# A change to a kernel

A Trainium2 kernel in raw Bass. Each change is traced through the code before it is run; then its result is given, and at the end why.

## The inputs

From the reference program:

~~~python
kernel_name = 'mk_adj_ffn_d2_adj_r2_c61b6f'
~~~

The reference program's inputs, by name, type and shape:

~~~text
x: float32 [128, 64, 128]
adj: float32 [128, 64, 64]
L0_gnn_epsilon: float32 []
L0_gnn_W1: float32 [128, 512]
L0_gnn_b1: float32 [512]
L0_gnn_rms_weight: float32 [512]
L0_gnn_W2: float32 [512, 128]
L0_gnn_b2: float32 [128]
L0_ffn_W1: float32 [128, 512]
L0_ffn_b1: float32 [512]
L0_ffn_Wg: float32 [512, 8]
L0_ffn_bg: float32 [8]
L0_ffn_Wd: float32 [8, 512, 128]
L0_ffn_bd: float32 [8, 128]
L1_gnn_W: float32 [128, 128]
L1_gnn_b: float32 [128]
L1_ffn_Wr: float32 [128, 8]
L1_ffn_br: float32 [8]
L1_ffn_W1: float32 [8, 128, 256]
L1_ffn_b1: float32 [8, 256]
L1_ffn_W2: float32 [8, 256, 128]
L1_ffn_b2: float32 [8, 128]
L1_ffn_gamma: float32 [128]
L1_ffn_beta: float32 [128]
~~~

## The kernel

This version passes the check below. Parts that the changes do not touch are left out, as marked.

~~~python
from contextlib import ExitStack
import concourse.bass as bass
from concourse import mybir
F32 = mybir.dt.float32
F16 = mybir.dt.float16
I32 = mybir.dt.int32
U32 = mybir.dt.uint32
ALU = mybir.AluOpType
ACT = mybir.ActivationFunctionType
AX = mybir.AxisListType
P = 128
GRAPHS, NODES, D = 128, 64, 128
HID = 512
EXPERTS = 8
FF = 256
TOKENS = GRAPHS * NODES
TILES = TOKENS // P
PER = 4
GROUPS = TILES // PER
WIDE = PER * P
CH = HID // P
# ... lines 22 to 28 stand in the diff
RMS_EPS = 1e-6
CAPACITY = float(-(-TOKENS * 5 // (4 * EXPERTS)))
BATCHES = (TILES + EXPERTS + PER - 1) // PER
# ... lines 32 to 34 left out
REGION = EXPERTS * STRIDE + (BLOCKS - TILES) * P
class Group:
    LIMIT = GROUPS
    def __init__(self, i, off):
        self.i, self.off = i, off
        self.parity = off % 2
        self.half = i + off // 2
        self.n = i * 2 + off
    def plus(self, k):
        return type(self)(self.i, self.off + k)
    def live(self):
        return not isinstance(self.n, int) or 0 <= self.n < self.LIMIT
    def tile(self, t):
        return self.n * PER + t
# ... lines 49 to 52 left out
def reached(eng, sem, count):
    if not isinstance(count, int) or count > 0:
        eng.wait_ge(sem, count)
def over_groups(eng, body, lead, tail, kind=Group, ahead=1):
    pairs = (kind.LIMIT - lead - ahead) // 2
    for n in range(lead):
        body(kind(0, n))
    with eng.Fori(0, pairs) as i:
        body(kind(i, lead))
        body(kind(i, lead + 1))
    for n in range(lead + 2 * pairs, kind.LIMIT + tail):
        body(kind(0, n))
def build(nc, x_in, adj_in, eps_in, gw1_in, gb1_in, rms_in, gw2_in, gb2_in, fw1_in, fb1_in, wg_in,
# ... lines 66 to 72 left out
    class Carve:
        def __init__(self, tensor):
            self.tensor, self.at = tensor, 0
        def take(self, *shape, dt=F32):
            n = 1
            for s in shape:
                n *= s
            words = n if dt == F32 else n // 2
            v = self.tensor[:, self.at:self.at + words]
            self.at += words
            if dt == F16:
                v = v.bitcast(F16)
            if len(shape) == 2:
                v = v.rearrange("p (a b) -> p a b", b=shape[1])
            if len(shape) == 3:
                v = v.rearrange("p (a b c) -> p a b c", b=shape[1], c=shape[2])
            return v
    with ctx:
        X = sb("X", [P, TILES, D])
        XN3 = sb("XN3", [P, TILES, D])
        ROWS_IN = nc.dram_tensor("rows_in", (REGION, D), F32)
# ... lines 94 to 98 left out
        FW1 = [sb(f"FW1{s}", [P, HID], F16) for s in "HL"]
        NWT = [sb(f"NWT{s}", [P, D], F16) for s in "HL"]
        PIECE = 512
        L1_PIECE = EXPERTS
        PIECES = L1_PIECE + EXPERTS
        WEXP = sb("WEXP", [P, PIECES, 2 * PIECE + D], F16)
        W1_AT, W2_AT = (0, PIECE), (FF, PIECE + FF)
# ... lines 106 to 112 stand in the diff
            n_rows += n
        BROW = sb("BROW", [2, n_rows], F16)
        ROWS_A = row_at["nb"]
        ROWSCALE = sb("ROWSCALE", [2, 1])
        def brow(k, a, n):
            return BROW[0:2, row_at[k] + a:row_at[k] + a + n]
        IDENT = sb("IDENT", [P, P])
# ... lines 120 to 122 left out
        ONES16 = sb("ONES16", [P, P], F16)
        BEFORE16 = sb("BEFORE16", [P, P], F16)
# ... lines 125 to 128 left out
        POS = sb("POS", [P, TILES], U32)
# ... lines 130 to 132 left out
        RIOTA = sb("RIOTA", [P, EXPERTS])
# ... lines 134 to 137 left out
        FB1 = sb("FB1", [P, CH])
        FB1R = sb("FB1R", [CH, P])
        BGB = sb("BGB", [P, EXPERTS])
# ... lines 141 to 152 left out
        WORK = sb("WORK", [P, WORK_WORDS])
        PS = ctx.enter_context(nc.psum_tensor("PS", [P, 8, 512], F32))
# ... lines 155 to 157 left out
        S_GW2 = near.take(CH, D)
        late = Carve(SLOT3[:])
        S_FW1 = late.take(HID)
# ... lines 161 to 171 stand in the diff
        A_GH = [a2.take(WIDE, dt=F16) for _ in range(2)]
        A_GL = [a2.take(WIDE, dt=F16) for _ in range(2)]
        A_SS = [a2.take(1) for _ in range(2)]
# ... lines 175 to 179 left out
        A_RSTD = [a2.take(PER) for _ in range(2)]
        hidden_at = a2.at
        A_H = [a2.take(HID) for _ in range(4)]
# ... lines 183 to 217 stand in the diff
        PROB_SUM = b.take(TILES, 1)
        s_x = Carve(XN3[:, :, :].rearrange("p a b -> p (a b)"))
# ... lines 220 to 223 left out
        S_HL = [s_x.take(CH, WIDE, dt=F16) for _ in range(2)]
        assert s_x.at <= TILES * D
# ... lines 226 to 232 stand in the diff
        C_Y = [c.take(PER, D) for _ in range(2)]
        C_XN = c.take(PER, D)
# ... lines 235 to 252 left out
        D_NB = d.take(PER)
# ... lines 254 to 265 left out
        w_near, w_late = sem("weights_near"), sem("weights_late")
# ... lines 267 to 269 left out
        prep_hi, prep_done, transposed = sem("weights_hi_ready"), sem("weights_ready"), sem("weights_transposed")
        piece_scaled, piece_lo = sem("piece_scaled"), sem("piece_lo_ready")
        load = [sem("load_even"), sem("load_odd")]
        store = [sem("store_even"), sem("store_odd")]
        A = {k: sem("A_" + k) for k in (
            "mv", "veps", "rstd", "xn", "xn_hi", "xn_lo",
            "offd", "deg", "dis",
            "adjT", "adj_hi", "adj_lo",
            "agg", "agg_hi", "agg_lo",
            "h", "sq", "seps", "rs", "norm",
            "silu", "hT", "hT_hi", "hT_lo",
            "y", "x1")}
        B = {k: sem("B_" + k) for k in (
            "mv", "veps", "rstd", "nb", "xn", "xT", "xT_hi", "xT_lo",
            "h", "gelu", "logits", "lg", "step", "onehot", "rank", "pos")}
        zeroed, scattered, cleared = sem("B_zeroed"), sem("B_scattered"), sem("B_cleared")
        T = {k: sem("T_" + k) for k in ("ends", "tails", "step", "numbers", "rows", "table", "places", "z", "exp", "prob")}
        S = {k: sem("S_" + k) for k in (
            "xT", "xT_hi", "xT_lo", "h", "gelu", "h_hi", "h_lo", "y", "out")}
# ... lines 289 to 319 left out
        def _(sp):
# ... lines 321 to 335 left out
            def late_weights():
                sp.wait_ge(buffers_clear, 3)
                for dst, src in ((S_FW1, fw1_in), (S_WG, wg_in.rearrange("(c p) e -> p c e", p=P)), (S_NW, nw_in),
                                 (FB1R[:], fb1_in.rearrange("(c p) -> c p", p=P)), (BGB[:], bg_in.partition_broadcast(P)),
                                 (BR[:], br_in.partition_broadcast(P)), (GAMMA[:], gamma_in.partition_broadcast(P)),
                                 (BETA[:], beta_in.partition_broadcast(P)), (WR[:], wr_in),
# ... lines 342 to 350 stand in the diff
            def l1_expert_weights():
                sp.dma_start(S_EXP[:, L1_PIECE:, 0:FF], ew1_in.rearrange("e d f -> d e f")).then_inc(w_experts_l1, 16)
# ... lines 353 to 356 left out
            sp.wait_ge(zeroed, 1)
# ... lines 358 to 374 left out
            def s_load(q):
                rows = block_numbers(q, 1, REGION // P - 1)
# ... lines 377 to 414 left out
        def _(pool):
# ... lines 416 to 447 left out
            def ln_power(g, k, sems):
                power(NORM[k]["rs"], NORM[k]["ve"], sems["veps"], g.n + 1, sems["rstd"], PER)
            def a_rstd(g):
                power(A_RSTD[g.parity], A_VE[g.parity], A["veps"], g.n + 1, A["rstd"], PER)
            def a_offd(g):
                pool.wait_ge(load[g.parity], g.half * 48 + 48)
                reached(pool, A["deg"], g.n)
                nc.gpsimd.tensor_tensor(A_OFF, A_ADJ[g.parity], NOTI[:, :].unsqueeze(1).broadcast_to([P, PER, P]), ALU.mult).then_inc(A["offd"], 1)
            def a_xlo(g):
                j = g.parity
                pool.wait_ge(A["xn_hi"], g.n + 1)
                pool.wait_ge(A["xn"], g.n + 1)
                reached(pool, A["agg"], g.n - 1)
                nc.gpsimd.tensor_tensor(A_XL[j], A_XN[j], A_XH[j], ALU.subtract).then_inc(A["xn_lo"], 1)
# ... lines 462 to 467 stand in the diff
                        n = g.tile(t)
                        power(A_RS[t % 2], A_SE[t % 2], A["seps"], n + 1, A["rs"], 1)
# ... lines 470 to 483 stand in the diff
                                        ALU.subtract).then_inc(piece_lo, 1)
            a_offd(Group(0, 0))
            a_rstd(Group(0, 0))
# ... lines 487 to 505 stand in the diff
                    n = g.tile(t)
                    nc.gpsimd.indirect_dma_start(out=C_Y[g.parity][:, t], out_offset=None, in_=ROWS_OUT[:, :],
                                                 in_offset=bass.IndirectOffsetOnAxis(ap=POS[:, n:n + 1], axis=0)).then_inc(gathered[g.parity], 16)
# ... lines 509 to 542 left out
        def _(act):
# ... lines 544 to 558 left out
            def late_rows_hi():
                nc.scalar.activation(M_ROWB, S_ROWB, ACT.Copy, scale=ROWSCALE[:, 0:1]).then_inc(prep_hi, 1)
                nc.scalar.activation(EBIAS[:], S_EB, ACT.Copy, scale=SCALE).then_inc(prep_hi, 1)
# ... lines 562 to 567 left out
            def adj_hi(g):
                act.wait_ge(A["adjT"], g.n + 1)
                nc.scalar.activation(ADJH[:, bass.ds(g.n * PER, PER), :], PS[:, 0, :].rearrange("p (a b) -> p a b", b=P), ACT.Copy).then_inc(A["adj_hi"], 1)
            def xn_hi(g):
                act.wait_ge(A["xn"], g.n + 1)
                reached(act, A["agg"], g.n - 1)
                nc.scalar.activation(A_XH[g.parity], A_XN[g.parity], ACT.Copy).then_inc(A["xn_hi"], 1)
# ... lines 575 to 581 stand in the diff
                        n = g.tile(t)
                        act.wait_ge(A["h"], n + 1)
                        reached(act, A["rs"], n - 1)
                        reached(act, A["sq"], n - 1)
                        nc.scalar.activation(A_JUNK[t % 2], PS[:, 2 + t % 2, :], ACT.Square, scale=UNSCALE * HID ** -0.5,
                                             accum_out=A_SS[t % 2]).then_inc(A["sq"], 1)
                    if t == 0 and g.plus(1).live():
                        adj_hi(g.plus(1))
                    g1, t1 = behind(g, t, 1)
                    g2, t2 = behind(g, t, 2)
                    if g2.live():
                        n = g2.tile(t2)
                        act.wait_ge(A["hT"], n + 1)
                        reached(act, A["y"], n - 1)
                        nc.scalar.activation(A_HH[t2 % 2], PS[:, 4 + t2 % 2, :].rearrange("p (a b) -> p a b", b=P), ACT.Copy).then_inc(A["hT_hi"], 1)
                    if t == 0 and g.plus(1).live():
                        xn_hi(g.plus(1))
                    if t == 1 and g.plus(-1).live():
                        piece(g.plus(-1))
                    if g1.live():
                        n = g1.tile(t1)
                        act.wait_ge(A["norm"], n + 1)
# ... lines 604 to 652 stand in the diff
                act.wait_ge(S["xT"], q.n + 1)
                reached(act, S["h"], (q.n - 1) * CH)
                nc.scalar.activation(S_XH[q.parity], PS[:, 0, :], ACT.Copy).then_inc(S["xT_hi"], 1)
            def s_gelu(q, c):
                act.wait_ge(S["h"], q.n * CH + c + 1)
                reached(act, S["h_lo"], q.n * CH - CH + c + 1)
                nc.scalar.activation(S_H[:, c], PS[:, 1 + c, :], ACT.Gelu, bias=FB1[:, c:c + 1], scale=UNSCALE).then_inc(S["gelu"], 1)
# ... lines 660 to 710 left out
            def d_norm(g):
# ... lines 712 to 715 left out
                for t in range(PER):
                    last = nc.scalar.activation(D_NORM[g.parity][:, t], PS[:, 4 + g.parity, t * D:(t + 1) * D], ACT.Identity,
                                                bias=D_NB[:, t:t + 1], scale=NORM["D"]["rs"][:, t:t + 1])
# ... lines 719 to 732 left out
        def _(dve):
            def split_rows(dst, staged, masked):
                return nc.vector.scalar_tensor_tensor(dst, staged, SCALE, masked, ALU.mult, ALU.subtract)
            def near_lo():
# ... lines 737 to 742 left out
                nc.vector.tensor_tensor(EPSL[:], EPSI, EPSH[:], ALU.subtract).then_inc(prep_done, 1)
                dve.wait_ge(prep_hi, 1)
                split_rows(BROW[:, 0:ROWS_A], S_ROWA, M_ROWA)
                for n, (dst, src) in enumerate(((GW1, S_GW1), (GW2, S_GW2))):
                    dve.wait_ge(prep_hi, n + 2)
                    nc.vector.scalar_tensor_tensor(dst[1][:], src, SCALE, dst[0][:], ALU.mult, ALU.subtract).then_inc(prep_done, 1)
            def late_lo():
# ... lines 750 to 766 stand in the diff
                dve.drain()
                for t in range(PER):
                    last = nc.vector.bn_aggr(mv[:, t], st[:, t])
                last.then_inc(s_mv, 1)
                dve.wait_ge(s_mv, at)
                nc.vector.tensor_scalar(ve, mv[:, :, 1], LN_EPS, None, ALU.add).then_inc(s_ve, 1)
# ... lines 773 to 778 left out
            def ln_stats(g, k, sems):
                statistics(x_tile(g), NORM[k]["st"], NORM[k]["mv"], NORM[k]["ve"], sems["mv"], sems["veps"], g.n + 1)
            def ln_shift(k, at, sems):
                dve.wait_ge(sems["rstd"], at)
                nc.vector.scalar_tensor_tensor(NORM[k]["nb"], NORM[k]["mv"][:, :, 0], -1.0, NORM[k]["rs"], ALU.mult, ALU.mult).then_inc(sems["nb"], 1)
            def a_stats(g):
                dve.wait_ge(load[g.parity], g.half * 48 + 48)
                statistics(x_tile(g), A_STATS[g.parity], A_MV[g.parity], A_VE[g.parity], A["mv"], A["veps"], g.n + 1)
# ... lines 787 to 791 left out
                normalise(lambda t: A_XN[j][:, t], x_tile(g), A_MV[j], A_RSTD[j], A["xn"])
            def a_deg(g):
                dve.wait_ge(A["offd"], g.n + 1)
                nc.vector.tensor_reduce(DEG[:, bass.ds(g.n * PER, PER)], A_OFF, AX.X, ALU.add).then_inc(A["deg"], 1)
            def a_adjlo(g):
                dve.wait_ge(A["adj_hi"], g.n + 1)
                s = bass.ds(g.n * PER, PER)
                nc.vector.tensor_tensor(ADJL[:, s, :], PS[:, 0, :].rearrange("p (a b) -> p a b", b=P), ADJH[:, s, :], ALU.subtract).then_inc(A["adj_lo"], 1)
# ... lines 800 to 806 stand in the diff
                    g1, t1 = behind(g, t, 1)
# ... lines 808 to 813 stand in the diff
                        reached(dve, A["hT"], n - 3)
                        nc.vector.scalar_tensor_tensor(A_H[t1], PS[:, 2 + t1 % 2, :], A_RS[t1 % 2][:, 0:1], RMSW[:],
                                                       ALU.mult, ALU.mult).then_inc(A["norm"], 1)
                    if t == 2 and g.plus(2).live():
                        a_stats(g.plus(2))
                    if g.live():
                        dve.wait_ge(A["sq"], g.tile(t) + 1)
                        nc.vector.tensor_scalar(A_SE[t % 2], A_SS[t % 2], RMS_EPS, None, ALU.add).then_inc(A["seps"], 1)
                    if t == 3 and up.live():
                        a_agglo(up)
                    if t == 1 and up.live():
                        a_adjlo(up)
                    if g2.live():
                        n = g2.tile(t2)
                        dve.wait_ge(A["hT_hi"], n + 1)
                        reached(dve, A["y"], n - 1)
# ... lines 830 to 849 stand in the diff
            dve.wait_ge(const_done, 1)
            nc.vector.tensor_scalar(HALVES[:, 0:1], LANE[:], float(NODES), None, ALU.is_lt)
            nc.vector.tensor_scalar(HALVES[:, 1:2], LANE[:], float(NODES), None, ALU.is_ge)
            nc.vector.tensor_scalar(ROWSCALE[:], IDENT[0:2, 1:2], SCALE, None, ALU.mult).then_inc(row_scale, 1)
            a_adjlo(g0)
            a_xn(g0)
            a_deg(g0)
# ... lines 857 to 921 stand in the diff
                ins.then_inc(T["step"], 1)
                dve.wait_ge(T["step"], step[0])
# ... lines 924 to 964 left out
                nc.vector.tensor_tensor(S_XL[q.parity], PS[:, 0, :], S_XH[q.parity], ALU.subtract).then_inc(S["xT_lo"], 1)
# ... lines 966 to 1001 left out
                nc.vector.tensor_tensor(C_XL, PS[:, 0, :], C_XH, ALU.subtract).then_inc(C["xT_lo"], 1)
# ... lines 1003 to 1023 left out
                nc.vector.tensor_tensor(ADJL[:, s, :], PS[:, 1, :].rearrange("p (a b) -> p a b", b=P), ADJH[:, s, :], ALU.subtract).then_inc(E["xT_lo"], 1)
# ... lines 1025 to 1117 left out
                nc.vector.scalar_tensor_tensor(D_NB, NORM["D"]["mv"][:, :, 0], -1.0, NORM["D"]["rs"], ALU.mult, ALU.mult).then_inc(DD["nb"], 1)
# ... lines 1119 to 1121 left out
            def d_body(g):
                for t in range(PER):
                    g2, t2 = behind(g, t, 2)
                    a2, ta2 = behind(g, t, -2)
# ... lines 1126 to 1141 left out
        def _(pe):
            pe.wait_ge(const_done, 1)
            def product(dst, lhs, rhs, start=True, stop=True):
                nc.tensor.matmul(dst, lhs[0], rhs[0], start=start, stop=False)
                nc.tensor.matmul(dst, lhs[0], rhs[1], start=False, stop=False)
# ... lines 1147 to 1153 stand in the diff
            def a_aggregate(g):
# ... lines 1155 to 1163 stand in the diff
                    product(dst, lhs, adj, stop=False)
                    last = product(dst, lhs, (EPSH[:], EPSL[:]), start=False)
# ... lines 1166 to 1187 stand in the diff
                        nc.tensor.matmul(dst, ONE2[:], brow("gb1", 0, HID), start=True, stop=False)
                        product(dst, (A_GH[g.parity][:, s], A_GL[g.parity][:, s]), (GW1[0][:], GW1[1][:]), start=False).then_inc(A["h"], 1)
                    if t == 0 and up.live():
                        a_transpose(up)
                    if g2.live():
                        n = g2.tile(t2)
                        pe.wait_ge(A["silu"], n + 1)
                        reached(pe, A["hT_lo"], n - 1)
                        for c in range(CH):
                            last = nc.tensor.transpose(PS[:, 4 + t2 % 2, c * P:(c + 1) * P], A_H[t2][:, c * P:(c + 1) * P], IDENT[:])
                        last.then_inc(A["hT"], 1)
                    if g3.live():
# ... lines 1200 to 1267 stand in the diff
            nc.tensor.matmul(PS[:, 6, 0:2 * P], ONES[:], T_DIAG.rearrange("p a b -> p (a b)"), start=True, stop=True).then_inc(T["rows"], 1)
            def s_transpose(q):
# ... lines 1270 to 1289 left out
            def s_body(q):
                up = q.plus(1)
# ... lines 1292 to 1318 left out
                    nc.tensor.matmul(dst, ONE2[:], brow("nb", 0, D), start=True, stop=False)
# ... lines 1320 to 1349 left out
            nc.tensor.matmul(PS[:, 0, 0:EXPERTS], MEANT[:], WR[:], start=True, stop=True).then_inc(R["logits"], 1)
# ... lines 1351 to 1355 left out
            nc.tensor.matmul(PS[:, 2, 0:TOPK * P], ONES[:], R_DIAG[:, 0:TOPK].rearrange("p a b -> p (a b)"), start=True, stop=True).then_inc(R["rows"], 1)
            pe.wait_ge(R["diagonal"], 2)
            nc.tensor.matmul(PS[:, 5, 0:TOPK * P], ONES[:], R_DIAG[:, TOPK:].rearrange("p a b -> p (a b)"), start=True, stop=True).then_inc(R["rows"], 1)
# ... lines 1359 to 1426 left out
~~~

## The check

Each version is built for the chip and then run in the instruction-level simulator with its race detector on. The run must end, and the outputs must be finite and agree with the reference within bounds. A version can fail by a data race, a semaphore race, a deadlock, NaN or inf, wrong values, a read of memory that it has not written, or a refusal by the build. The simulator fills memory that was never written with NaN and refuses most reads of bytes that still belong to an earlier tile. The race detector takes semaphore waits and drains, with what follows from them, as order. Queue order serves between TensorE's matmuls and transposes, except in the row-tile case below; on another engine it does not order a compute instruction's write after an earlier compute instruction's read, whatever the distance. It also counts as data races, when nothing orders them, two engines on one PSUM bank and 32-partition quadrant, reads included; two matmuls from different row tiles of one tiling mode into one bank and quadrant; and two Pool instructions in which different Q7 cores both read or both write the same 16 partitions, the cores being counted from each operand's start partition. A wait on an engine's compute instruction covers its earlier compute instructions. Most reads of SBUF or PSUM bytes last written under another tensor's name are refused, padding included.

## Change 1, to the kernel above

~~~diff
--- before.py
+++ after.py
@@ -22,7 +22,8 @@
 FCH = FF // P
 TOPK = 2
 LO_ROW = 32
-WORK_WORDS = 11520
+WORK_WORDS = 12032
+LAG = 5
 SCALE = 64.0
 UNSCALE = 1.0 / SCALE
 LN_EPS = 1e-5
@@ -106,7 +107,7 @@
         assert PIECES == GROUPS and PIECE == 2 * FF == WIDE
         EBIAS = sb("EBIAS", [P, FF + D], F16)
         CHOSEN = sb("CHOSEN", [P, TILES, 2 * TOPK], F16)
-        ROWS = dict(gb1=HID, gb2=D, nb=D, bd=EXPERTS * D)
+        ROWS = dict(gb1=HID, gb2=D, nb=D)
         row_at, n_rows = {}, 0
         for k, n in ROWS.items():
             row_at[k] = n_rows
@@ -161,11 +162,30 @@
         S_WG = late.take(CH, EXPERTS)
         S_NW = late.take(D)
         S_EB = late.take(FF + D)
+        b = Carve(WORK[:, :])
+        NORM = {"B": dict(st=b.take(PER, 6), mv=b.take(PER, 2), ve=b.take(PER), rs=b.take(PER), nb=b.take(PER))}
+        B_XH = b.take(WIDE, dt=F16)
+        B_XL = b.take(WIDE, dt=F16)
+        rows_at = b.at
+        B_H = b.take(CH, WIDE)
+        LOGITS = b.take(TILES, EXPERTS)
+        LOGIT_MAX = b.take(PER, 1)
+        FIRST = b.take(PER, 1)
+        MARK = b.take(PER, EXPERTS)
+        PLACE = b.take(PER, EXPERTS)
+        ONEHOT = [b.take(PER + 1, EXPERTS, dt=F16) for _ in range(2)]
+        PLACES = b.take(TILES)
+        ZERO = b.take(D)
+        AFTER_B = b.at
+        late_rows = Carve(WORK[:, rows_at:])
+        n_late = D + EXPERTS * D
+        S_ROWB = late_rows.take(n_late)[0:2, :]
+        M_ROWB = late_rows.take(n_late, dt=F16)[0:2, :]
         WORK_A = WORK_WORDS - 3 * WIDE
         a = Carve(WORK[:, WORK_A:])
         A_ADJ = [a.take(PER, P) for _ in range(2)]
         A_OFF = a.take(PER, P)
-        a2 = Carve(WORK[:, 0:WORK_A])
+        a2 = Carve(WORK[:, AFTER_B:WORK_A])
         A_XN = [a2.take(PER, D) for _ in range(2)]
         A_XH = [a2.take(PER, D, dt=F16) for _ in range(2)]
         A_XL = [a2.take(PER, D, dt=F16) for _ in range(2)]
@@ -183,35 +203,21 @@
         A_HH = [a2.take(CH, P, dt=F16) for _ in range(2)]
         A_HL = [a2.take(CH, P, dt=F16) for _ in range(2)]
         A_JUNK = [a2.take(HID, dt=F16) for _ in range(2)]
-        rows = Carve(WORK[:, hidden_at:])
+        rows = Carve(WORK[:, AFTER_B + hidden_at:])
         S_ROWA = rows.take(ROWS_A)[0:2, :]
         M_ROWA = rows.take(ROWS_A, dt=F16)[0:2, :]
         EPSI = rows.take(P)
-        S_ROWB = a2.take(n_rows - ROWS_A)[0:2, :]
-        M_ROWB = a2.take(n_rows - ROWS_A, dt=F16)[0:2, :]
-        assert a2.at <= WORK_A
-        b = Carve(WORK[:, :])
-        NORM = {"B": dict(st=b.take(PER, 6), mv=b.take(PER, 2), ve=b.take(PER), rs=b.take(PER), nb=b.take(PER))}
-        B_XH = b.take(WIDE, dt=F16)
-        B_XL = b.take(WIDE, dt=F16)
-        B_H = b.take(CH, WIDE)
-        LOGITS = b.take(TILES, EXPERTS)
-        LOGIT_MAX = b.take(PER, 1)
-        FIRST = b.take(PER, 1)
-        MARK = b.take(PER, EXPERTS)
-        PLACE = b.take(PER, EXPERTS)
-        ONEHOT = [b.take(PER + 1, EXPERTS, dt=F16) for _ in range(2)]
+        assert AFTER_B + a2.at <= WORK_A
+        b = Carve(WORK[:, AFTER_B:])
         T_COUNT, T_BLOCKS, T_MASK = b.take(EXPERTS), b.take(EXPERTS), b.take(EXPERTS)
         T_FULL = b.take(EXPERTS, ROWS_OF)
         T_SUM = [b.take(2 * EXPERTS) for _ in range(2)]
         T_NUMBERS = b.take(2)
         T_BEFORE = b.take(1)
         T_DIAG = b.take(2, P)
-        PLACES = b.take(TILES)
         T_MOVE = b.take(EXPERTS)
         T_OVER = b.take(TILES, EXPERTS)
         T_PLACE = b.take(TILES)
-        ZERO = b.take(D)
         PROB_MAX = b.take(TILES, 1)
         PROB_Z = b.take(TILES, EXPERTS)
         PROB_E = b.take(TILES, EXPERTS)
@@ -226,7 +232,7 @@
         S_XH = [b.take(WIDE, dt=F16) for _ in range(2)]
         S_XL = [b.take(WIDE, dt=F16) for _ in range(2)]
         S_W = [b.take(2 * PIECE + D, dt=F16) for _ in range(PER)]
-        assert b.at <= WORK_WORDS
+        assert AFTER_B + b.at <= WORK_WORDS
         c = Carve(WORK[:, :])
         for k in ("C", "E"):
             NORM[k] = dict(st=c.take(PER, 6), mv=c.take(PER, 2), ve=c.take(PER), rs=c.take(PER), nb=c.take(PER))
@@ -342,9 +348,8 @@
                                  (S_EB[0:EXPERTS, 0:FF], eb1_in), (S_EB[0:EXPERTS, FF:FF + D], eb2_in),
                                  (S_EB[LO_ROW:LO_ROW + EXPERTS, 0:FF], eb1_in), (S_EB[LO_ROW:LO_ROW + EXPERTS, FF:FF + D], eb2_in)):
                     sp.dma_start(dst, src).then_inc(w_late, 16)
-                for name, src in (("nb", nb_in), ("bd", bd_in.rearrange("e d -> (e d)"))):
-                    at = row_at[name] - ROWS_A
-                    sp.dma_start(S_ROWB[:, at:at + ROWS[name]], src.partition_broadcast(2)).then_inc(w_late, 16)
+                for at, n, src in ((0, D, nb_in), (D, EXPERTS * D, bd_in.rearrange("e d -> (e d)"))):
+                    sp.dma_start(S_ROWB[:, at:at + n], src.partition_broadcast(2)).then_inc(w_late, 16)
                 for c in range(CH):
                     sp.dma_start(S_EXP[:, 0:EXPERTS, c * D:(c + 1) * D],
                                  wd_in.rearrange("e (c p) d -> c p e d", p=P)[c]).then_inc(w_experts_l0, 16)
@@ -462,6 +467,11 @@
             def a_deg(g):
                 pool.wait_ge(A["deg"], g.n + 1)
                 nc.gpsimd.tensor_tensor(DIS[:, bass.ds(g.n * PER, PER)], DEG[:, bass.ds(g.n * PER, PER)], NEGH[:, 0:PER], ALU.pow).then_inc(A["dis"], 1)
+            def b_scatter(g, t):
+                pool.wait_ge(B["pos"], g.n + 1)
+                n = g.tile(t)
+                nc.gpsimd.indirect_dma_start(out=ROWS_IN[:, :], out_offset=bass.IndirectOffsetOnAxis(ap=POS[:, n:n + 1], axis=0),
+                                             in_=XN3[:, n, :], in_offset=None).then_inc(scattered, 16)
             def a_body(g):
                 for t in range(PER):
                     if g.live():
@@ -470,14 +480,16 @@
                     if t == 0 and g.plus(1).live():
                         a_xlo(g.plus(1))
                         a_offd(g.plus(1))
+                    if t == 1 and g.plus(-2).live():
+                        ln_power(g.plus(-2), "B", B)
                     if t == 2 and g.plus(2).live():
                         a_rstd(g.plus(2))
                     if t == 3 and g.plus(1).live():
                         a_deg(g.plus(1))
-                    if isinstance(g.n, int) and g.n == GROUPS and t == 0:
-                        ln_power(Group(0, 0), "B", B)
                     if t == 1 and g.plus(-1).live():
                         piece_lo_part(g.plus(-1))
+                    if g.plus(-LAG).live():
+                        b_scatter(g.plus(-LAG), t)
             def piece_lo_part(g):
                 pool.wait_ge(piece_scaled, g.n + 1)
                 nc.gpsimd.tensor_tensor(WEXP[:, bass.ds(g.n, 1), PIECE:2 * PIECE], S_EXP[:, bass.ds(g.n, 1), :], WEXP[:, bass.ds(g.n, 1), 0:PIECE],
@@ -487,19 +499,8 @@
             a_xlo(Group(0, 0))
             a_deg(Group(0, 0))
             a_rstd(Group(0, 1))
-            over_groups(pool, a_body, 2, 1)
-            def b_scatter(g):
-                pool.wait_ge(B["pos"], g.n + 1)
-                for t in range(PER):
-                    n = g.tile(t)
-                    nc.gpsimd.indirect_dma_start(out=ROWS_IN[:, :], out_offset=bass.IndirectOffsetOnAxis(ap=POS[:, n:n + 1], axis=0),
-                                                 in_=XN3[:, n, :], in_offset=None).then_inc(scattered, 16)
-            for n in range(1, 3):
-                ln_power(Group(0, n), "B", B)
-            for n in range(GROUPS):
-                if n + 3 < GROUPS:
-                    ln_power(Group(0, n + 3), "B", B)
-                b_scatter(Group(0, n))
+            for n in range(GROUPS + LAG):
+                a_body(Group(0, n))
             def c_gather(g):
                 reached(pool, C["x2"], g.n - 1)
                 for t in range(PER):
@@ -575,7 +576,25 @@
             def agg_hi(g):
                 act.wait_ge(A["agg"], g.n + 1)
                 reached(act, A["h"], g.tile(-4))
-                nc.scalar.activation(A_GH[g.parity], PS[:, 1, :], ACT.Copy).then_inc(A["agg_hi"], 1)
+                nc.scalar.activation(A_GH[g.parity], PS[:, 0, :], ACT.Copy).then_inc(A["agg_hi"], 1)
+            def ln_normalise(dst, src, k, at, sems):
+                act.wait_ge(sems["nb"], at)
+                for t in range(PER):
+                    last = nc.scalar.activation(dst(t), src(t), ACT.Identity, bias=NORM[k]["nb"][:, t:t + 1], scale=NORM[k]["rs"][:, t:t + 1])
+                last.then_inc(sems["xn"], 1)
+            def tile_of(tensor, g):
+                return lambda t: tensor[:, bass.ds(g.n * PER + t, 1), :].rearrange("p a b -> p (a b)")
+            def b_norm(g):
+                act.wait_ge(piece_lo, g.n + 1)
+                ln_normalise(tile_of(XN3, g), tile_of(X, g), "B", g.n + 1, B)
+            def b_x_hi(g):
+                act.wait_ge(B["xT"], g.n + 1)
+                reached(act, B["h"], g.n * CH)
+                nc.scalar.activation(B_XH, PS[:, 7, :], ACT.Copy).then_inc(B["xT_hi"], 1)
+            def b_gelu(g, c):
+                act.wait_ge(B["h"], g.n * CH + c + 1)
+                reached(act, B["logits"], g.n)
+                nc.scalar.activation(B_H[:, c], PS[:, 1, :], ACT.Gelu, bias=FB1[:, c:c + 1], scale=UNSCALE).then_inc(B["gelu"], 1)
             def a_body(g):
                 for t in range(PER):
                     if g.live():
@@ -604,49 +623,24 @@
                         nc.scalar.activation(A_H[t1], A_H[t1], ACT.Silu).then_inc(A["silu"], 1)
                     if t == 2 and g.plus(1).live():
                         agg_hi(g.plus(1))
-                if isinstance(g.n, int) and g.n == GROUPS - 1:
+                    if t == 2 and g.plus(-2).live():
+                        b_norm(g.plus(-2))
+                    if t == 0 and g.plus(-4).live():
+                        b_gelu(g.plus(-4), CH - 1)
+                    if t > 0 and g.plus(-3).live():
+                        b_gelu(g.plus(-3), t - 1)
+                    if t == 0 and g.plus(-3).live():
+                        b_x_hi(g.plus(-3))
+                if g.n == 1:
                     late_hi()
+                    late_rows_hi()
+                    act.wait_ge(prep_done, 4)
             adj_hi(Group(0, 0))
             xn_hi(Group(0, 0))
             near_hi()
             agg_hi(Group(0, 0))
-            over_groups(act, a_body, 2, 1)
-            def ln_normalise(dst, src, k, at, sems):
-                act.wait_ge(sems["nb"], at)
-                for t in range(PER):
-                    last = nc.scalar.activation(dst(t), src(t), ACT.Identity, bias=NORM[k]["nb"][:, t:t + 1], scale=NORM[k]["rs"][:, t:t + 1])
-                last.then_inc(sems["xn"], 1)
-            def tile_of(tensor, g):
-                return lambda t: tensor[:, bass.ds(g.n * PER + t, 1), :].rearrange("p a b -> p (a b)")
-            def b_norm(g):
-                ln_normalise(tile_of(XN3, g), tile_of(X, g), "B", g.n + 1, B)
-            def b_x_hi(g):
-                act.wait_ge(B["xT"], g.n + 1)
-                reached(act, B["h"], g.n * CH)
-                nc.scalar.activation(B_XH, PS[:, 4, :], ACT.Copy).then_inc(B["xT_hi"], 1)
-            def b_gelu(g, c):
-                act.wait_ge(B["h"], g.n * CH + c + 1)
-                reached(act, B["logits"], g.n)
-                nc.scalar.activation(B_H[:, c], PS[:, 5 + c % 2, :], ACT.Gelu, bias=FB1[:, c:c + 1], scale=UNSCALE).then_inc(B["gelu"], 1)
-            def b_body(g):
-                if g.plus(1).live():
-                    for c in range(CH):
-                        b_gelu(g.plus(1), c)
-                if g.plus(2).live():
-                    b_x_hi(g.plus(2))
-                if g.plus(3).live():
-                    b_norm(g.plus(3))
-            act.wait_ge(piece_lo, PIECES)
-            b_norm(Group(0, 0))
-            late_rows_hi()
-            b_norm(Group(0, 1))
-            b_x_hi(Group(0, 0))
-            b_norm(Group(0, 2))
-            act.wait_ge(prep_done, 4)
-            for c in range(CH):
-                b_gelu(Group(0, 0), c)
-            b_x_hi(Group(0, 1))
-            over_groups(act, b_body, 2, 0, ahead=3)
+            for n in range(GROUPS + LAG):
+                a_body(Group(0, n))
             act.wait_ge(T["z"], 1)
             nc.scalar.activation(PROB_E, PROB_Z, ACT.Exp).then_inc(T["exp"], 1)
             def s_x_hi(q):
@@ -750,17 +744,18 @@
                 dve.wait_ge(prep_hi, 4)
                 nc.vector.scalar_tensor_tensor(FW1[1][:], S_FW1, SCALE, FW1[0][:], ALU.mult, ALU.subtract)
                 dve.wait_ge(transposed, 1)
-                nc.vector.tensor_copy(FB1[:], PS[:, 0, D:D + CH]).then_inc(prep_done, 1)
+                nc.vector.tensor_copy(FB1[:], PS[:, 7, D:D + CH]).then_inc(prep_done, 1)
             def late_rows_lo():
                 dve.wait_ge(prep_hi, 5)
-                split_rows(BROW[:, ROWS_A:], S_ROWB, M_ROWB)
+                split_rows(BROW[:, ROWS_A:], S_ROWB[:, 0:D], M_ROWB[:, 0:D])
+                split_rows(WEXP[0:2, 0:EXPERTS, 2 * PIECE:], S_ROWB[:, D:].rearrange("p (e d) -> p e d", d=D),
+                           M_ROWB[:, D:].rearrange("p (e d) -> p e d", d=D))
                 dve.wait_ge(prep_hi, 6)
                 rows = slice(LO_ROW, LO_ROW + EXPERTS)
                 nc.vector.scalar_tensor_tensor(EBIAS[rows, :], S_EB[rows, :], SCALE, EBIAS[rows, :], ALU.mult, ALU.subtract)
-                nc.vector.tensor_scalar(NWT[0][:], PS[:, 0, 0:D], SCALE, None, ALU.mult)
+                nc.vector.tensor_scalar(NWT[0][:], PS[:, 7, 0:D], SCALE, None, ALU.mult)
                 dve.drain()
-                nc.vector.tensor_copy(WEXP[0:2, 0:EXPERTS, 2 * PIECE:], brow("bd", 0, EXPERTS * D).rearrange("p (e d) -> p e d", d=D))
-                nc.vector.scalar_tensor_tensor(NWT[1][:], PS[:, 0, 0:D], SCALE, NWT[0][:], ALU.mult, ALU.subtract).then_inc(prep_done, 1)
+                nc.vector.scalar_tensor_tensor(NWT[1][:], PS[:, 7, 0:D], SCALE, NWT[0][:], ALU.mult, ALU.subtract).then_inc(prep_done, 1)
             def statistics(tiles, st, mv, ve, s_mv, s_ve, at):
                 for t in range(PER):
                     nc.vector.bn_stats(st[:, t], tiles(t))
@@ -800,7 +795,44 @@
             def a_agglo(g):
                 dve.wait_ge(A["agg_hi"], g.n + 1)
                 reached(dve, A["h"], g.tile(-4))
-                nc.vector.tensor_tensor(A_GL[g.parity], PS[:, 1, :], A_GH[g.parity], ALU.subtract).then_inc(A["agg_lo"], 1)
+                nc.vector.tensor_tensor(A_GL[g.parity], PS[:, 0, :], A_GH[g.parity], ALU.subtract).then_inc(A["agg_lo"], 1)
+            def b_stats(g):
+                dve.wait_ge(A["x1"], g.n + 1)
+                reached(dve, B["xn"], g.n)
+                ln_stats(g, "B", B)
+            def b_xlo(g):
+                dve.wait_ge(B["xT_hi"], g.n + 1)
+                reached(dve, B["h"], g.n * CH)
+                nc.vector.tensor_tensor(B_XL, PS[:, 7, :], B_XH, ALU.subtract).then_inc(B["xT_lo"], 1)
+            wide = [P, PER, EXPERTS]
+            STEPS = 6
+            def b_step(g, k, ins):
+                ins.then_inc(B["step"], 1)
+                dve.wait_ge(prep_done, 4)
+                dve.wait_ge(B["step"], g.n * STEPS + k)
+            def b_pick(g):
+                lg = LOGITS[:, bass.ds(g.n * PER, PER), :]
+                oh = ONEHOT[g.parity]
+                dve.wait_ge(B["logits"], g.n + 1)
+                nc.vector.tensor_tensor(lg, PS[:, 7, 0:PER * EXPERTS].rearrange("p (a b) -> p a b", b=EXPERTS),
+                                        BGB[:, :].unsqueeze(1).broadcast_to(wide), ALU.add).then_inc(B["lg"], 1)
+                dve.wait_ge(prep_done, 4)
+                dve.wait_ge(B["lg"], g.n + 1)
+                b_step(g, 1, nc.vector.tensor_reduce(LOGIT_MAX[:, :, 0], lg, AX.X, ALU.max))
+                b_step(g, 2, nc.vector.tensor_tensor(MARK, lg, LOGIT_MAX.broadcast_to(wide), ALU.is_ge))
+                b_step(g, 3, nc.vector.tensor_tensor(MARK, MARK, RIOTA[:, :].unsqueeze(1).broadcast_to(wide), ALU.mult))
+                b_step(g, 4, nc.vector.tensor_reduce(FIRST[:, :, 0], MARK, AX.X, ALU.max))
+                nc.vector.tensor_tensor(oh[:, 1:], MARK, FIRST.broadcast_to(wide), ALU.is_equal).then_inc(B["onehot"], 1)
+                dve.wait_ge(B["onehot"], g.n + 2)
+                reached(dve, B["rank"], g.n)
+                with nc.allow_low_precision("whole numbers up to 512"):
+                    nc.vector.tensor_reduce(ONEHOT[1 - g.parity][:, 0], oh.rearrange("p t e -> p e t"), AX.X, ALU.add)
+            def b_place(g):
+                dve.wait_ge(B["rank"], g.n + 1)
+                b_step(g, 5, nc.vector.tensor_tensor(PLACE, ONEHOT[g.parity][:, 1:], PS[:, 7, 0:PER * EXPERTS].rearrange("p (a b) -> p a b", b=EXPERTS), ALU.mult))
+                at = bass.ds(g.n * PER, PER)
+                b_step(g, 6, nc.vector.tensor_reduce(PLACES[:, at], PLACE, AX.X, ALU.add))
+                nc.vector.tensor_copy(POS[:, at], PLACES[:, at]).then_inc(B["pos"], 1)
             def a_body(g):
                 up = g.plus(1)
                 for t in range(PER):
@@ -808,6 +840,8 @@
                     g2, t2 = behind(g, t, 2)
                     if t == 0 and up.live():
                         a_xn(up)
+                    if t == 3 and g.plus(-1).live():
+                        a_out(g.plus(-1))
                     if g1.live():
                         n = g1.tile(t1)
                         dve.wait_ge(A["rs"], n + 1)
@@ -830,20 +864,23 @@
                         nc.vector.tensor_tensor(A_HL[t2 % 2], PS[:, 4 + t2 % 2, :].rearrange("p (a b) -> p a b", b=P), A_HH[t2 % 2], ALU.subtract).then_inc(A["hT_lo"], 1)
                     if t == 1 and up.live():
                         a_deg(up)
-                    if t == 3 and g.plus(-1).live():
-                        a_out(g.plus(-1))
-                    if isinstance(g.n, int) and g.n == GROUPS and t == 0:
-                        dve.wait_ge(A["agg"], GROUPS)
-                        dve.wait_ge(A["x1"], 1)
-                        ln_stats(g0, "B", B)
-                    if isinstance(g.n, int) and g.n == GROUPS and t == 2:
-                        ln_shift("B", 1, B)
-                if isinstance(g.n, int) and g.n == GROUPS - 1:
+                    if t == 0 and g.plus(-2).live():
+                        b_stats(g.plus(-2))
+                    if t == 0 and g.plus(-3).live():
+                        b_xlo(g.plus(-3))
+                    if t == 1 and g.plus(-4).live():
+                        b_pick(g.plus(-4))
+                    if t == 2 and g.plus(-2).live():
+                        ln_shift("B", g.n - 1, B)
+                    if t == 3 and g.plus(-4).live():
+                        b_place(g.plus(-4))
+                if g.n == 1:
                     late_lo()
+                    late_rows_lo()
             def a_out(g):
                 dve.wait_ge(A["y"], g.tile(PER))
                 s = bass.ds(g.n * PER, PER)
-                nc.vector.scalar_tensor_tensor(X[:, s, :], PS[:, 6 + g.parity, :].rearrange("p (a b) -> p a b", b=D), UNSCALE, X[:, s, :],
+                nc.vector.scalar_tensor_tensor(X[:, s, :], PS[:, 6, :].rearrange("p (a b) -> p a b", b=D), UNSCALE, X[:, s, :],
                                                ALU.mult, ALU.add).then_inc(A["x1"], 1)
             g0 = Group(0, 0)
             a_stats(g0)
@@ -857,65 +894,10 @@
             near_lo()
             a_stats(g0.plus(1))
             a_agglo(g0)
-            over_groups(dve, a_body, 2, 1)
-            def b_stats(g):
-                dve.wait_ge(A["x1"], GROUPS)
-                reached(dve, B["xn"], g.n)
-                ln_stats(g, "B", B)
-            def b_xlo(g):
-                dve.wait_ge(B["xT_hi"], g.n + 1)
-                reached(dve, B["h"], g.n * CH)
-                nc.vector.tensor_tensor(B_XL, PS[:, 4, :], B_XH, ALU.subtract).then_inc(B["xT_lo"], 1)
-            wide = [P, PER, EXPERTS]
-            STEPS = 6
-            def b_step(g, k, ins):
-                ins.then_inc(B["step"], 1)
-                dve.wait_ge(prep_done, 4)
-                dve.wait_ge(B["step"], g.n * STEPS + k)
-            def b_pick(g):
-                lg = LOGITS[:, bass.ds(g.n * PER, PER), :]
-                oh = ONEHOT[g.parity]
-                dve.wait_ge(B["logits"], g.n + 1)
-                nc.vector.tensor_tensor(lg, PS[:, 1, 0:PER * EXPERTS].rearrange("p (a b) -> p a b", b=EXPERTS),
-                                        BGB[:, :].unsqueeze(1).broadcast_to(wide), ALU.add).then_inc(B["lg"], 1)
-                dve.wait_ge(prep_done, 4)
-                dve.wait_ge(B["lg"], g.n + 1)
-                b_step(g, 1, nc.vector.tensor_reduce(LOGIT_MAX[:, :, 0], lg, AX.X, ALU.max))
-                b_step(g, 2, nc.vector.tensor_tensor(MARK, lg, LOGIT_MAX.broadcast_to(wide), ALU.is_ge))
-                b_step(g, 3, nc.vector.tensor_tensor(MARK, MARK, RIOTA[:, :].unsqueeze(1).broadcast_to(wide), ALU.mult))
-                b_step(g, 4, nc.vector.tensor_reduce(FIRST[:, :, 0], MARK, AX.X, ALU.max))
-                nc.vector.tensor_tensor(oh[:, 1:], MARK, FIRST.broadcast_to(wide), ALU.is_equal).then_inc(B["onehot"], 1)
-                dve.wait_ge(B["onehot"], g.n + 2)
-                reached(dve, B["rank"], g.n)
-                with nc.allow_low_precision("whole numbers up to 512"):
-                    nc.vector.tensor_reduce(ONEHOT[1 - g.parity][:, 0], oh.rearrange("p t e -> p e t"), AX.X, ALU.add)
-            def b_place(g):
-                dve.wait_ge(B["rank"], g.n + 1)
-                b_step(g, 5, nc.vector.tensor_tensor(PLACE, ONEHOT[g.parity][:, 1:], PS[:, 7, 0:PER * EXPERTS].rearrange("p (a b) -> p a b", b=EXPERTS), ALU.mult))
-                at = bass.ds(g.n * PER, PER)
-                b_step(g, 6, nc.vector.tensor_reduce(PLACES[:, at], PLACE, AX.X, ALU.add))
-                nc.vector.tensor_copy(POS[:, at], PLACES[:, at]).then_inc(B["pos"], 1)
-            def b_body(g):
-                if g.live():
-                    b_pick(g)
-                if g.plus(2).live():
-                    b_xlo(g.plus(2))
-                if g.plus(3).live():
-                    b_stats(g.plus(3))
-                if g.live():
-                    b_place(g)
-                if g.plus(3).live():
-                    ln_shift("B", g.n + 4, B)
             nc.vector.memset(ZERO, 0.0).then_inc(zeroed, 1)
             nc.vector.tensor_scalar(ONEHOT[0][:, 0], EXPERT_ROW[:], 1.0 / P, None, ALU.mult).then_inc(B["onehot"], 1)
-            b_stats(g0.plus(1))
-            ln_shift("B", 2, B)
-            b_xlo(g0)
-            b_stats(g0.plus(2))
-            ln_shift("B", 3, B)
-            late_rows_lo()
-            b_xlo(g0.plus(1))
-            over_groups(dve, b_body, 2, 0, ahead=3)
+            for n in range(GROUPS + LAG):
+                a_body(Group(0, n))
             step = [0]
             def table(ins):
                 step[0] += 1
@@ -1147,7 +1129,7 @@
                 return nc.tensor.matmul(dst, lhs[1], rhs[0], start=False, stop=stop)
             def a_transpose(g):
                 pe.wait_ge(load[g.parity], g.half * 48 + 48)
-                reached(pe, A["adj_lo"], g.n)
+                reached(pe, A["agg_lo"], g.n)
                 for t in range(PER):
                     last = nc.tensor.transpose(PS[:, 0, t * P:(t + 1) * P], A_ADJ[g.parity][:, t], IDENT[:])
                 last.then_inc(A["adjT"], 1)
@@ -1155,9 +1137,8 @@
                 j = g.parity
                 pe.wait_ge(A["adj_lo"], g.n + 1)
                 pe.wait_ge(A["xn_lo"], g.n + 1)
-                reached(pe, A["agg_lo"], g.n)
-                for t in range(PER):
-                    dst = PS[:, 1, t * P:(t + 1) * P]
+                for t in range(PER):
+                    dst = PS[:, 0, t * P:(t + 1) * P]
                     lhs = (A_XH[j][:, t], A_XL[j][:, t])
                     at = bass.ds(g.n * PER + t, 1)
                     adj = (ADJH[:, at, :].rearrange("p a b -> p (a b)"), ADJL[:, at, :].rearrange("p a b -> p (a b)"))
@@ -1166,22 +1147,57 @@
                 last.then_inc(A["agg"], 1)
             def late_transposes():
                 pe.wait_ge(w_late, LATE)
-                pe.wait_ge(A["adj_lo"], GROUPS)
-                nc.tensor.transpose(PS[:, 0, 0:D], S_NW, IDENT[:])
-                nc.tensor.transpose(PS[:, 0, D:D + CH], FB1R[:], IDENT[0:CH, 0:CH]).then_inc(transposed, 1)
+                nc.tensor.transpose(PS[:, 7, 0:D], S_NW, IDENT[:])
+                nc.tensor.transpose(PS[:, 7, D:D + CH], FB1R[:], IDENT[0:CH, 0:CH]).then_inc(transposed, 1)
+            def four_transposes(bank, src, out_sem):
+                for t in range(PER):
+                    last = nc.tensor.transpose(PS[:, bank, t * P:(t + 1) * P], src(t), IDENT[:])
+                last.then_inc(out_sem, 1)
+            def b_transpose(g):
+                pe.wait_ge(B["xn"], g.n + 1)
+                reached(pe, B["pos"], g.n - 1)
+                four_transposes(7, lambda t: XN3[:, bass.ds(g.n * PER + t, 1), :].rearrange("p a b -> p (a b)"), B["xT"])
+            def b_hidden(g, c):
+                pe.wait_ge(B["xT_lo"], g.n + 1)
+                reached(pe, B["gelu"], g.n * CH + c)
+                s = slice(c * P, (c + 1) * P)
+                product(PS[:, 1, :], (FW1[0][:, s], FW1[1][:, s]), (B_XH, B_XL)).then_inc(B["h"], 1)
+            def b_logits(g):
+                pe.wait_ge(B["gelu"], g.n * CH + CH)
+                if g.plus(1).live():
+                    pe.wait_ge(B["xT_lo"], g.n + 2)
+                reached(pe, B["pos"], g.n)
+                for t in range(PER):
+                    s = slice(t * P, (t + 1) * P)
+                    for c in range(CH):
+                        last = nc.tensor.matmul(PS[:, 7, t * EXPERTS:(t + 1) * EXPERTS], B_H[:, c, s], S_WG[:, c],
+                                                start=(c == 0), stop=(c == CH - 1))
+                last.then_inc(B["logits"], 1)
+            def b_rank(g):
+                pe.wait_ge(B["onehot"], g.n + 2)
+                oh = ONEHOT[g.parity]
+                nc.tensor.matmul(PS[:, 7, 0:PER * EXPERTS], BEFORE16[:], oh[:, 1:].rearrange("p t e -> p (t e)"), start=True, stop=False)
+                for t in range(PER):
+                    last = nc.tensor.matmul(PS[:, 7, t * EXPERTS:PER * EXPERTS], ONES16[:], oh[:, t:t + 1].broadcast_to([P, PER - t, EXPERTS]),
+                                            start=False, stop=(t == PER - 1))
+                last.then_inc(B["rank"], 1)
             def a_body(g):
                 up = g.plus(1)
                 for t in range(PER):
                     g2, t2 = behind(g, t, 2)
                     g3, t3 = behind(g, t, 3)
+                    if t == 0 and g.plus(-4).live():
+                        b_hidden(g.plus(-4), CH - 1)
+                    if t == 1 and g.plus(-4).live():
+                        b_logits(g.plus(-4))
+                    if t > 0 and g.plus(-3).live():
+                        b_hidden(g.plus(-3), t - 1)
                     if t == 2 and up.live():
                         a_aggregate(up)
                     if g.live():
                         n = g.tile(t)
                         if t == 0:
                             pe.wait_ge(A["agg_lo"], g.n + 1)
-                            if isinstance(g.n, int) and g.n == GROUPS - 1:
-                                late_transposes()
                         reached(pe, A["norm"], n - 1)
                         dst = PS[:, 2 + t % 2, :]
                         s = slice(t * P, (t + 1) * P)
@@ -1200,68 +1216,26 @@
                         n = g3.tile(t3)
                         pe.wait_ge(A["hT_lo"], n + 1)
                         if t3 == 0:
-                            reached(pe, A["x1"], g3.n - 1)
-                        dst = PS[:, 6 + g3.parity, t3 * D:(t3 + 1) * D]
+                            reached(pe, A["x1"], g3.n)
+                        dst = PS[:, 6, t3 * D:(t3 + 1) * D]
                         nc.tensor.matmul(dst, ONE2[:], brow("gb2", 0, D), start=True, stop=False)
                         for c in range(CH):
                             last = product(dst, (A_HH[t3 % 2][:, c], A_HL[t3 % 2][:, c]), (GW2[0][:, c], GW2[1][:, c]), start=False, stop=(c == CH - 1))
                         last.then_inc(A["y"], 1)
+                    if t == 2 and g.plus(-4).live():
+                        b_rank(g.plus(-4))
+                    if t == 3 and g.plus(-2).live():
+                        b_transpose(g.plus(-2))
+                if g.n == 1:
+                    late_transposes()
+                    pe.wait_ge(prep_done, 5)
             g0 = Group(0, 0)
             a_transpose(g0)
             pe.wait_ge(prep_done, 1)
             a_aggregate(g0)
             pe.wait_ge(prep_done, 3)
-            over_groups(pe, a_body, 2, 1)
-            def four_transposes(bank, src, out_sem):
-                for t in range(PER):
-                    last = nc.tensor.transpose(PS[:, bank, t * P:(t + 1) * P], src(t), IDENT[:])
-                last.then_inc(out_sem, 1)
-            def b_transpose(g):
-                pe.wait_ge(B["xn"], g.n + 1)
-                reached(pe, B["xT_lo"], g.n)
-                four_transposes(4, lambda t: XN3[:, bass.ds(g.n * PER + t, 1), :].rearrange("p a b -> p (a b)"), B["xT"])
-            def b_hidden(g, c):
-                pe.wait_ge(B["xT_lo"], g.n + 1)
-                reached(pe, B["gelu"], g.n * CH + c - 1)
-                s = slice(c * P, (c + 1) * P)
-                product(PS[:, 5 + c % 2, :], (FW1[0][:, s], FW1[1][:, s]), (B_XH, B_XL)).then_inc(B["h"], 1)
-            def b_logits(g):
-                pe.wait_ge(B["gelu"], g.n * CH + CH)
-                reached(pe, B["lg"], g.n)
-                for t in range(PER):
-                    s = slice(t * P, (t + 1) * P)
-                    for c in range(CH):
-                        last = nc.tensor.matmul(PS[:, 1, t * EXPERTS:(t + 1) * EXPERTS], B_H[:, c, s], S_WG[:, c],
-                                                start=(c == 0), stop=(c == CH - 1))
-                last.then_inc(B["logits"], 1)
-            def b_rank(g):
-                pe.wait_ge(B["onehot"], g.n + 2)
-                reached(pe, B["pos"], g.n)
-                oh = ONEHOT[g.parity]
-                nc.tensor.matmul(PS[:, 7, 0:PER * EXPERTS], BEFORE16[:], oh[:, 1:].rearrange("p t e -> p (t e)"), start=True, stop=False)
-                for t in range(PER):
-                    last = nc.tensor.matmul(PS[:, 7, t * EXPERTS:PER * EXPERTS], ONES16[:], oh[:, t:t + 1].broadcast_to([P, PER - t, EXPERTS]),
-                                            start=False, stop=(t == PER - 1))
-                last.then_inc(B["rank"], 1)
-            def b_body(g):
-                if g.live():
-                    b_logits(g)
-                if g.plus(1).live():
-                    for c in range(CH):
-                        b_hidden(g.plus(1), c)
-                if g.plus(2).live():
-                    b_transpose(g.plus(2))
-                if g.live():
-                    b_rank(g)
-            pe.wait_ge(A["hT_lo"], TILES)
-            b_transpose(g0)
-            pe.wait_ge(prep_done, 4)
-            pe.wait_ge(A["x1"], GROUPS)
-            for c in range(CH):
-                b_hidden(g0, c)
-            b_transpose(g0.plus(1))
-            for n in range(GROUPS):
-                b_body(Group(0, n))
+            for n in range(GROUPS + LAG):
+                a_body(Group(0, n))
             pe.wait_ge(B["pos"], GROUPS)
             nc.tensor.matmul(PS[:, 7, 0:EXPERTS], ONES16[:], ONEHOT[GROUPS % 2][:, 0], start=True, stop=True).then_inc(T["ends"], 1)
             pe.wait_ge(T["numbers"], 1)
~~~

### Trace

**Step 1. Hunks in order.**
- Constants: `WORK_WORDS` becomes 12032, `LAG = 5`.
- `ROWS` loses `bd`, so BROW shrinks.
- PLACES and ZERO move up behind the phase-B buffers, which stay at the start of WORK. S_ROWB and M_ROWB overlay from `rows_at`. `a2` and the table buffers start at AFTER_B.
- SP: the same two late row DMAs keep their offsets in S_ROWB, now written as 0 and D.
- Pool: B rstd and scatter go into `a_body`.
- ACT: B norm, x_hi and gelu go into `a_body`. Aggregation is read from bank 0, xT from bank 7, h from bank 1.
- DVE: B stats, xlo, pick and place are merged, `a_out` comes earlier in t=3, and late work runs after trip 1.
- PE: aggregation uses bank 0, y uses bank 6 only, B hidden uses bank 1, and xT, logits and rank use bank 7.
- All four loops are unrolled to GROUPS+5 = 21 trips.

**Step 2. Space.** NORM B takes 44 words and XH/XL take 512, so `rows_at` = 556. B_H is 2048 (2604), LOGITS 512 (3116), maxima 8, MARK/PLACE 64 (3188), ONEHOT 40 (3228), PLACES 64 and ZERO 128, giving AFTER_B = 3420. The large `a2` takes sum to 6656 words plus roughly 90 small ones, ending near 10170 against WORK_A = 12032-1536 = 10496. The second `b` carve plus AFTER_B holds the same items as the old carve, which fitted 11520. Per partition, WORK grows 512*4 = 2048 bytes and BROW shrinks 1024*2 = 2048 bytes, so the total is unchanged.

**Step 3. Staged rows.** S_ROWB is 1152 words and M_ROWB 576, covering 556 to 2284, inside B_H (556 to 2604). ZERO and ONEHOT, now written before the loop, lie above. B_H is first written by `b_gelu(0,0)` in trip 3. ACT reads the staging and DVE splits it after trip 1. PE's `pe.wait_ge(prep_done, 5)` precedes any B product, so gelu(0,0), which waits on B["h"], is ordered after the last staging read.

**Step 4. Late weights at trip 1: deadlock?** SP issues all w_late DMAs before w_experts_l0 in one function. `piece(0)` already ran in trip 1 of a rolled loop whose first pieces come from wd, so those DMAs had to be issued by then. The body of `piece` is left out. PE finishes trip 1, transposes into bank 7, and waits for 5. ACT raises prep_hi to 4, 5 and 6 before waiting for prep_done 4. DVE's late_lo needs `transposed` and prep_hi 4, and raises 4; late_rows_lo raises 5. No cycle. PE cannot overwrite bank 7 before DVE's NWT reads, because it waits for 5.

**Step 5. The `bd` rows.** The split now writes `WEXP[0:2, 0:EXPERTS, 2 * PIECE:]` directly: 8 by 128 on both sides, the arithmetic that formerly went through BROW. The printed piece writes touch columns 0 to 1023 only, so the tail is disjoint. BROW from ROWS_A = 640 receives D = 128 values and n_rows = 768.

**Step 6. Bank 0.** In trip G, PE t=0 transposes G+1 after agg_lo ≥ G+1 (DVE, trip G-1, t=3). ACT adj_hi and DVE adj_lo read it. PE t=2 aggregates after adj_lo ≥ G+2, and adj_lo waited for adj_hi. Then agg_hi and agg_lo read, and the next transpose waits for agg_lo. At G=0 the preamble supplies transpose, adj_lo, aggregate, agg_lo = 1. Every alternate use is fenced.

**Step 7. Bank 7 in a middle trip, G=6.**
- x_hi(3) on ACT and xlo(3) on DVE read xT(3).
- `b_logits(2)` waits gelu ≥ 12, xT_lo ≥ 4, pos ≥ 2; so both xT readers and place(1) are finished.
- pick(2) reads, then raises onehot to 4; `b_rank(2)` waits for 4.
- place(2) reads and pos becomes 3; `b_transpose(4)` waits pos ≥ 3.

First trips: b_transpose(1) in G=3 has `reached(pos, 0)`, which emits no wait. Does that leave x_hi(0)/xlo(0) unordered? No: b_hidden(0,0) earlier on PE waited xT_lo ≥ 1, and xlo waited xT_hi. Last: logits(15) at G=19 needs no xT wait beyond the one taken for transposition 15; place(15) is at G=19 and scatter(15) at G=20, the last trip.

**Step 8. Bank 1 and B_H.** hidden(g,c) waits gelu ≥ 4g+c, so one bank suffices. gelu(g,0) waits logits ≥ g before overwriting B_H. B_XH and B_XL wait for h ≥ 4g. All closed by counts.

**Step 9. Bank 6.** In trip G the y of tile 4G-1 is at PE t=2, and tile 4G at t=3 waits x1 ≥ G. Could that wedge? DVE's `a_out(G-1)` now stands ahead of `if g1.live()` in t=3 and needs only y ≥ 4G. That y needs hT_lo(4G-1), from DVE t=1. The moved line is what makes the wait early enough.

**Step 10. Cross-engine cycle inside trip G.** PE t=0 hidden(G-4,3) needs gelu(G-4,2), ACT t=3 of G-1. ACT t=0 gelu(G-4,3), then x_hi(G-3), follow; DVE t=0 xlo follows; PE t=1 logits follows; ACT t=1 gelu(G-3,0) and DVE t=1 pick follow; PE t=2 rank and DVE t=3 place follow. b_stats(G-2) at DVE t=0, power at Pool t=1, ln_shift at DVE t=2 with count G-1, b_norm at ACT t=2, transpose at PE t=3. Each edge points forward.

**Step 11. LayerNorm buffers and XN3.** b_stats waits xn ≥ g before rewriting st, mv and ve; the xn chain includes nb and rstd, so Pool's and DVE's own reads are covered. b_norm(g) waits piece_lo ≥ g+1; 16 pieces of 512 words match 16 groups of 4*128 in size. The S_EXP declaration is left out, but that wait is the per-piece form of the removed `piece_lo, PIECES`.

**Step 12. One-hot and scatter.** ONEHOT[0][:,0] is written after const_done; the writer of EXPERT_ROW is left out. The carry reduce waits rank ≥ g, protecting the other parity buffer; the next pick's onehot increment covers the carry. b_scatter(G-5) waits pos ≥ G-4, met one trip before. Clearing ROWS_IN was never waited for by the printed scatter path, and SP's ranges are left out; zeroed now comes earlier, which cannot delay that clear.

**Step 13. Removed waits.** `x1, GROUPS` and `hT_lo, TILES` guarded banks 4 to 6, which B no longer uses. Afterwards PE waits pos ≥ 16, following every DVE read of bank 6, before T writes it. The table buffers overlay `a2`, whose last readers precede B's last group through y, x1 and xn.

**Step 14. Weighing.** No printed fault is found. The riskiest access is bank 7 shared by transposes, logits and ranks; it is closed by the waits of step 7, among them `pe.wait_ge(B["xT_lo"], g.n + 2)` and `reached(pe, B["pos"], g.n - 1)`. The remaining doubt lies in unseen SP lines (clearing, late DMA placement) and the unseen EXPERT_ROW writer. The forecast is a pass.

Verdict before the run: it passes the check (chance of passing: 77 in 100).

### Result

The version passed the check. It also gave the right result on a Trainium2 chip.

## Why change 1 passed

A near version failed with a data race:

~~~text
PsumBankConflict: PSUM bank conflict (core 0): DVE READ(PS) and the earlier PE WRITE(PS) both use PSUM bank 7, partitions 0-31, and nothing orders them: the earlier instruction is PE instruction #597 and engine DVE is only synchronized with PE instructions through #580.
Prior Instruction I-9312 :  PE Matmult out=[dt.float32@PS_set+3968:[[4096, 128], [1, 128]]] in=[dt.float32@IDENT_set:[[128, 128], [1, 128]], dt.float32@XN3_set+1408:[[8192, 128], [1, 128]]] start_tensor_calc=True stop_tensor_calc=True is_transpose=True tile_size=(128, 128) tile_position=(0, 0)  update:S[B_xT]++1
[cut]
~~~

From that version to this one:

~~~diff
--- before.py
+++ after.py
@@ -1156,5 +1156,5 @@
             def b_transpose(g):
                 pe.wait_ge(B["xn"], g.n + 1)
-                reached(pe, B["pos"], g.n - 2)
+                reached(pe, B["pos"], g.n - 1)
                 four_transposes(7, lambda t: XN3[:, bass.ds(g.n * PER + t, 1), :].rearrange("p a b -> p (a b)"), B["xT"])
             def b_hidden(g, c):
@@ -1167,4 +1167,5 @@
                 if g.plus(1).live():
                     pe.wait_ge(B["xT_lo"], g.n + 2)
+                reached(pe, B["pos"], g.n)
                 for t in range(PER):
                     s = slice(t * P, (t + 1) * P)
~~~

`PS[:, 7, :]` is shared by transposes, logits and ranks, so each PE write must wait for the last DVE read.

Trip 4 was the first weak place. On PE, `b_rank(0)` comes at t=2 and `b_transpose(2)` at t=3, while DVE's `b_place(0)` reads the ranks at t=3. Now `reached(pe, B["pos"], g.n - 1)` asks for pos ≥ 1, which `b_place(0)` raises.

The near version had `g.n - 2`, so count 0 and no wait. Its message names a transpose of `XN3_set+1408`, tile 11 (group 2, t=3), to `PS_set+3968`, bank 7 column 384. The DVE read is unnamed but very likely `b_place(0)`. From #581 through #597 there are 17 instructions: 13 matmuls of one y tile and 4 transposes. So #580 is the end of the hT transposes, whose order DVE got through `A["hT_hi"]` just before `b_place(0)`.

The added `reached(pe, B["pos"], g.n)` in `b_logits` matters for group 15: no transpose runs in trip 18, so nothing else orders `b_place(14)` before logits(15). That gap alone was not run.

The rule comes from the message and the check: two engines on one bank and quadrant need order. The PSUM page says such a collision is a real hardware error. The chip gave the right result for this version.

The trace in hindsight. The forecast was right. Step 7 decided it, with correct counts, though it did not single out group 15 for the logits wait.

Step 4, "in trip 1 of a rolled loop", is false: with lead=2, trips 0 and 1 stood before `Fori`.

Step 9, "The moved line is what makes the wait early enough", is false: at the old spot every earlier DVE wait of t=3 is met by PE work issued before y(4G).

Step 13, "guarded banks 4 to 6", is false: `x1` also guarded bank 7, since y used `6 + g3.parity`; now y uses bank 6 only.

Steps 4, 11 and 12 leaned on left-out lines (`late_hi`, `piece`, S_EXP, EXPERT_ROW, the clear). The pass settles those doubts for the simulator.

To carry over. When interleaved phases share one PSUM bank, list its writes and reads in trip order and check that each write's wait count covers the read just before it, including the last groups where a neighbouring stage, and its wait, has dropped out.
